# A change to a kernel

A Trainium2 kernel in raw Bass. Each change is traced through the code before it is run; then its result is given, and at the end why.

## The inputs

The reference program's inputs, by name, type and shape:

~~~text
r_dense_features: float32 [2048, 128]
ids: int32 [2048, 26]
tbl_0: float32 [1250, 128]
tbl_1: float32 [12500, 128]
tbl_2: float32 [1250, 128]
tbl_3: float32 [1250, 128]
tbl_4: float32 [125000, 128]
tbl_5: float32 [1250, 128]
tbl_6: float32 [1000, 128]
tbl_7: float32 [1000, 128]
tbl_8: float32 [1250, 128]
tbl_9: float32 [1000, 128]
tbl_10: float32 [12500, 128]
tbl_11: float32 [12500, 128]
tbl_12: float32 [1000, 128]
tbl_13: float32 [1250, 128]
tbl_14: float32 [1000, 128]
tbl_15: float32 [1000, 128]
tbl_16: float32 [1250, 128]
tbl_17: float32 [1000, 128]
tbl_18: float32 [1000, 128]
tbl_19: float32 [1250, 128]
tbl_20: float32 [1000, 128]
tbl_21: float32 [1000, 128]
tbl_22: float32 [12500, 128]
tbl_23: float32 [1250, 128]
tbl_24: float32 [12500, 128]
tbl_25: float32 [12500, 128]
W_top1: float32 [479, 512]
b_top1: float32 [512]
W_top2: float32 [512, 256]
b_top2: float32 [256]
W_top3: float32 [256, 1]
~~~

## The kernel

This version passes the check below.

~~~python
import concourse.bass as bass
from concourse import mybir
from contextlib import ExitStack
BATCH = 2048
DIM = 128
TABLE_ROWS = [1250, 12500, 1250, 1250, 125000, 1250, 1000, 1000, 1250, 1000, 12500, 12500, 1000,
              1250, 1000, 1000, 1250, 1000, 1000, 1250, 1000, 1000, 12500, 1250, 12500, 12500]
N_TABLES = len(TABLE_ROWS)
FEATURES = N_TABLES + 1
HIDDEN1 = 512
HIDDEN2 = 256
TILE = 128
N_TILES = BATCH // TILE
SLOTS = 2
GROUPS = N_TILES // SLOTS
GCOLS = SLOTS * TILE
LAST = GROUPS - 1
N_ONEHOT = 9
SMALL = min(TABLE_ROWS)
ONEHOT_TABLES = [f for f in range(N_TABLES) if TABLE_ROWS[f] == SMALL][:N_ONEHOT]
GATHERED_TABLES = [f for f in range(N_TABLES) if f not in ONEHOT_TABLES]
N_GATHERED = len(GATHERED_TABLES)
TABLE_ORDER = GATHERED_TABLES + ONEHOT_TABLES
SPLIT = N_GATHERED + 1
OH_ROWS = 8
OH_PARTS = SMALL // OH_ROWS
OH_HALVES = 1
HALF_ROWS = OH_ROWS // OH_HALVES
HALVES = N_ONEHOT * OH_HALVES
ONEHOT_BUFS = 3
EARLY_TABLES = 3
LOAD_PARTS = 112
PER_BANK = 512 // TILE
BATCH_SIZES = [min(PER_BANK, N_GATHERED - i) for i in range(0, N_GATHERED, PER_BANK)]
T_BATCHES = len(BATCH_SIZES)
EMB_SLOTS = 8
PACK = 4
GMM = TILE // PACK
CHUNK = 8
CHUNKS = GMM // CHUNK
PAIR_G = FEATURES - 1
GRAM_M = PACK * PAIR_G
ROWS = 32
LAST_M = (PACK - 1) * ROWS + PAIR_G
PER_GRAM = CHUNK * 128 // GCOLS
COPIES = -(-N_ONEHOT // 2)
BLOCK = 3
PAIR_KT = 3
BLOCKS = [(0, 0, 0), (12, 0, 78), (24, 0, 120),
          (3, 1, 0), (15, 1, 69), (18, 1, 102),
          (6, 2, 0), (9, 2, 60), (21, 2, 111)]
KT_BLOCKS = [[m for m in BLOCKS if m[1] == kt] for kt in range(PAIR_KT)]
BLOCKS.sort()
KT_ROWS = [127, 126, 126, 128]
BIAS_ROW = 126
KT1 = PAIR_KT + 1
M1 = HIDDEN1 // 128
M2 = HIDDEN2 // 128
N_MOVES = len(BLOCKS)
STORES = [(0, 12), (12, PAIR_G - 12)]
N_STORES = PACK * len(STORES)
def block_size(f):
    return min(BLOCK, PAIR_G - f), PAIR_G - f
def pair_row(f, g):
    place = [0] + [t + 1 for t in TABLE_ORDER]
    i, j = sorted((place[f], place[g + 1]))
    return i * (2 * FEATURES - i - 1) // 2 + j - i - 1
def batch_slot(n):
    slot = n % EMB_SLOTS
    return slot, sum(BATCH_SIZES[k % T_BATCHES] for k in range(slot, n + 1, EMB_SLOTS))
def bank_uses(bank, n):
    return len(range(bank, n, 2))
def batches_after(i):
    return [k for k in range(T_BATCHES) if max(0, N_ONEHOT - 1 - T_BATCHES + k) == i]
def build(nc, dense_t, ids, ids_t, tables, w1, w2, b2, w3, scratch, out):
    fp32 = mybir.dt.float32
    fp32r = mybir.dt.float32r
    i32 = mybir.dt.int32
    ALU = mybir.AluOpType
    ACT = mybir.ActivationFunctionType
    ids_v = ids.rearrange("(p t) f -> p (t f)", t=N_TILES)
    out_v = out.rearrange("(p t) o -> p (t o)", t=N_TILES)
    ctx = ExitStack()
    with ctx:
        def sb(name, shape, dt=fp32):
            return ctx.enter_context(nc.sbuf_tensor(name, shape, dt))
        def pb(name, shape):
            return ctx.enter_context(nc.psum_tensor(name, shape, fp32))
        def sem(name):
            return ctx.enter_context(nc.semaphore(name))
        def over(name, shape):
            with nc.sbuf_tensor(name + "_raw", shape, fp32) as raw:
                pass
            return raw, sb(name + "_low", shape, fp32r)
        def under(name, shape):
            return ctx2.enter_context(nc.sbuf_tensor(name, shape, fp32))
        ids_all = sb("ids_all", [128, N_TILES, N_GATHERED], i32)
        with nc.sbuf_tensor("ids_by_table", [128, GCOLS], i32) as ids_by_table:
            pass
        ids_cast = sb("ids_cast", [128, GCOLS], fp32r)
        emb = sb("emb", [128, EMB_SLOTS, PER_BANK, DIM])
        featT = sb("featT", [128, SLOTS * GMM, FEATURES, PACK])
        gram_all = sb("gram", [GRAM_M, PACK * PAIR_G * GMM])
        gram = gram_all[:, :].rearrange("p (j g k) -> p j g k", j=PACK, g=PAIR_G)
        last_gram = gram_all[0:PAIR_G, :].rearrange("f (g s) -> f g s", g=PAIR_G)
        with ExitStack() as ctx2:
            w1_last = under("w1_last", [128, KT1, HIDDEN1])
            w2_last = under("w2_last", [128, M1, HIDDEN2])
            h1_last = under("h1_last", [128, M1, GCOLS])
            feat_last = under("feat_last", [128, TILE, ROWS])
        table_high = sb("table_high", [OH_PARTS, N_ONEHOT, OH_ROWS * DIM], fp32r)
        table_raw, table_low = over("table", [OH_PARTS, N_ONEHOT, OH_ROWS * DIM])
        row_id_int = sb("row_id_int", [128, OH_ROWS], i32)
        row_id = sb("row_id", [128, OH_ROWS])
        x1 = sb("x1", [128, KT1, GCOLS])
        x1_high = sb("x1_high", [128, KT1, GCOLS], fp32r)
        x1_low = sb("x1_low", [128, KT1, GCOLS], fp32r)
        h1_high = sb("h1_high", [128, M1, GCOLS], fp32r)
        h1_low = sb("h1_low", [128, M1, GCOLS], fp32r)
        h2 = sb("h2", [128, M2, GCOLS])
        y = sb("y", [128, N_TILES])
        w1_high = sb("w1_high", [128, KT1, HIDDEN1], fp32r)
        w1_raw, w1_low = over("w1", [128, KT1, HIDDEN1])
        w2_high = sb("w2_high", [128, M1, HIDDEN2], fp32r)
        w2_raw, w2_low = over("w2", [128, M1, HIDDEN2])
        w3_sb = sb("w3_sb", [128, M2])
        b2_sb = sb("b2_sb", [128, M2])
        ident = sb("ident", [128, 128])
        ident_r = sb("ident_r", [128, 128], fp32r)
        onehot = sb("onehot", [128, ONEHOT_BUFS, HALF_ROWS, GCOLS], fp32r)
        ps_t = [pb(f"ps_t{i}", [128, PER_BANK * TILE]) for i in range(2)]
        ps_g = [pb(f"ps_g{i}", [128, CHUNK, 128]) for i in range(2)]
        ps_m = [pb(f"ps_m{i}", [128, 512]) for i in range(2)]
        ps_y = ps_m[1][:, 0:SLOTS]
        ids_loaded = sem("ids_loaded")
        ids_by_table_loaded = sem("ids_by_table_loaded")
        gathered = [sem(f"gathered{i}") for i in range(EMB_SLOTS)]
        dense_loaded = sem("dense_loaded")
        dense_copied = sem("dense_copied")
        dense_high = sem("dense_high")
        dense_low = sem("dense_low")
        vectors_loaded = sem("vectors_loaded")
        ident_ready = sem("ident_ready")
        row_ids_made = sem("row_ids_made")
        row_ids_cast = sem("row_ids_cast")
        setup_done = sem("setup_done")
        ids_casted = sem("ids_casted")
        table_loaded = [sem(f"table_loaded{i}") for i in range(N_ONEHOT)]
        table_high_made = sem("table_high_made")
        table_low_made = sem("table_low_made")
        table_in_bank = [sem(f"table_in_bank{h}") for h in range(2)]
        weights_loaded = [sem(f"weights_loaded{i}") for i in range(2)]
        weights_high_made = sem("weights_high_made")
        weights_low_made = sem("weights_low_made")
        ids_spread = sem("ids_spread")
        onehot_made = sem("onehot_made")
        onehot_used = sem("onehot_used")
        products_copied = sem("products_copied")
        transposed = sem("transposed")
        bank_copied = [sem(f"bank_copied{i}") for i in range(2)]
        gram_made = sem("gram_made")
        gram_copied = sem("gram_copied")
        last_gram_copied = [sem(f"last_gram_copied{i}") for i in range(2)]
        last_features_made = sem("last_features_made")
        gram_stored = [sem(f"gram_stored{b}") for b in range(SLOTS)]
        x1_packed = sem("x1_packed")
        x1_high_made = sem("x1_high_made")
        x1_low_made = sem("x1_low_made")
        h1_made = sem("h1_made")
        h1_high_made = sem("h1_high_made")
        h1_low_made = sem("h1_low_made")
        h2_made = sem("h2_made")
        h2_copied = sem("h2_copied")
        y_made = sem("y_made")
        y_copied = sem("y_copied")
        last_weights_loaded = sem("last_weights_loaded")
        last_x1_packed = [sem(f"last_x1_packed{kt}") for kt in range(PAIR_KT)]
        last_h1_made = sem("last_h1_made")
        last_h1_even = sem("last_h1_even")
        last_h1_odd = sem("last_h1_odd")
        last_h2_made = sem("last_h2_made")
        last_h2_even = sem("last_h2_even")
        last_h2_odd = sem("last_h2_odd")
        out_stored = sem("out_stored")
        def features(f, n, b=None):
            packs = slice(0, SLOTS * GMM) if b is None else slice(b * GMM, (b + 1) * GMM)
            return featT[:, packs, f:f + n, :].rearrange("d m f j -> d f m j")
        def last_features(f, n):
            return feat_last[:, :, f:f + n].rearrange("d s f -> d f s")
        def onehot_rows(q, i, n):
            at = i % PER_GRAM * GCOLS
            buffer = ps_g[0 if q == 0 else i // PER_GRAM % 2]
            return buffer[:, :, :].rearrange("p k n -> p (k n)")[:, at:at + n * GCOLS]
        def transposed_batch(q, b, i):
            n = (SLOTS * q + b) * T_BATCHES + i
            k = BATCH_SIZES[i]
            src = ps_t[n % 2][:, 0:k * TILE]
            if (q, b) == (LAST, 1):
                return last_features(1 + i * PER_BANK, k), src.rearrange("d (f s) -> d f s", f=k)
            return features(1 + i * PER_BANK, k, b), src.rearrange("d (f m j) -> d f m j", f=k, j=PACK)
        def tile_cols(b):
            return slice(b * TILE, (b + 1) * TILE)
        def gram_copy(b, c):
            n = b * CHUNKS + c
            src = ps_g[n % 2][0:GRAM_M, :, 0:GRAM_M].rearrange("p k (g j) -> p j g k", j=PACK)
            return gram[:, :, :, c * CHUNK:(c + 1) * CHUNK], src
        def last_gram_copy(c, s):
            at = s * GMM + c * CHUNK
            src = ps_g[c % 2][s * ROWS:s * ROWS + PAIR_G, :, s * PAIR_G:(s + 1) * PAIR_G]
            return last_gram[:, :, at:at + CHUNK], src.rearrange("f k g -> f g k")
        def last_block(f, kt, row):
            n, g = block_size(f)
            return x1[row:row + n * g, kt, tile_cols(1)], last_gram[f:f + n, f:PAIR_G, :]
        def h_bank(m):
            return ps_m[m % 2][:, 0:GCOLS]
        last_h1_banks = [ps[:, 0:TILE] for ps in ps_m + ps_t]
        last_h2_banks = [ps_g[1][:, m * CHUNK // 2, :] for m in range(M2)]
        last_y = ps_g[0][:, 0, 0:SLOTS]
        table_banks = [ps_g[1][0:OH_PARTS, h * CHUNK // 2:(h + 1) * CHUNK // 2, :].rearrange("p k n -> p (k n)")
                       for h in range(2)]
        table_halves = [slice(h * PER_BANK * TILE, (h + 1) * PER_BANK * TILE) for h in range(2)]
        weights = [(w1.rearrange("(k p) n -> p k n", p=128), w1_raw, w1_high, w1_low),
                   (w2.rearrange("(k p) n -> p k n", p=128), w2_raw, w2_high, w2_low)]
        WEIGHT_PARTS = [(0, k, k + 1) for k in range(KT1)] + [(1, k, k + 2) for k in range(0, M1, 2)]
        def weight_bank(n):
            w, first, last = WEIGHT_PARTS[n]
            return ps_m[n % 2][:, :].rearrange("p (k n) -> p k n", k=last - first)
        block = ctx.enter_context(nc.Block())
        @block.sync
        def _(sp):
            sp.dma_start(ids_all[:, :, :].rearrange("p t f -> p (t f)"), ids_v).then_inc(ids_loaded, 16)
            for i in range(N_ONEHOT):
                src = tables[ONEHOT_TABLES[i]].rearrange("(p k) d -> p (k d)", k=OH_ROWS)
                for p in (slice(0, LOAD_PARTS), slice(LOAD_PARTS, OH_PARTS)):
                    sp.dma_start(table_raw[p, i, :], src[p, :]).then_inc(table_loaded[i], 16)
            for n, (src, raw, _, _) in enumerate(weights):
                sp.dma_start(raw[:, :, :], src).then_inc(weights_loaded[n], 16)
            def store_gram(q, b):
                sp.wait_ge(gram_copied, CHUNKS * (SLOTS * q + b + 1))
                if q > 1:
                    sp.wait_ge(x1_packed, 16 * N_MOVES * (q - 1))
                for j in range(PACK):
                    for f, n in STORES:
                        sp.dma_start(scratch[q % 2, f:f + n, f:PAIR_G, b * TILE + j * GMM:b * TILE + (j + 1) * GMM],
                                     gram[f * PACK + j:(f + n - 1) * PACK + j + 1:PACK, j, f:PAIR_G, :])\
                            .then_inc(gram_stored[b], 16)
            def pack_x1(q, tiles):
                if q > 0:
                    sp.wait_ge(x1_high_made, q)
                    sp.wait_ge(x1_low_made, q)
                for b in range(tiles):
                    sp.wait_ge(gram_stored[b], 16 * N_STORES * (q + 1))
                for f, kt, row in BLOCKS:
                    n, g = block_size(f)
                    cols = slice(0, tiles * TILE)
                    sp.dma_start(x1[row:row + n * g, kt, cols], scratch[q % 2, f:f + n, f:PAIR_G, cols])\
                        .then_inc(x1_packed, 16)
            def load_dense(q):
                sp.wait_ge(dense_copied, q)
                sp.wait_ge(dense_high, q)
                sp.wait_ge(dense_low, q)
                sp.dma_start(x1[:, PAIR_KT, :], dense_t[:, q * GCOLS:(q + 1) * GCOLS]).then_inc(dense_loaded, 16)
            for q in range(LAST):
                store_gram(q, 0)
                load_dense(q + 1)
                store_gram(q, 1)
                pack_x1(q, SLOTS)
            sp.wait_ge(onehot_used, HALVES * GROUPS)
            sp.dma_start(w1_last[:, :, :], weights[0][0]).then_inc(last_weights_loaded, 16)
            sp.dma_start(w2_last[:, :, :], weights[1][0]).then_inc(last_weights_loaded, 16)
            store_gram(LAST, 0)
            pack_x1(LAST, 1)
            sp.wait_ge(last_gram_copied[0], CHUNKS)
            sp.wait_ge(last_gram_copied[1], CHUNKS)
            for move in KT_BLOCKS[0]:
                sp.dma_start(*last_block(*move)).then_inc(last_x1_packed[0], 16)
            sp.wait_ge(y_copied, GROUPS)
            sp.dma_start(out_v, y[:, :]).then_inc(out_stored, 16)
            sp.wait_ge(out_stored, 16)
        @block.gpsimd
        def _(pool):
            pool.memset(ident[:, :], 0.0).then_inc(ident_ready, 1)
            pool.wait_ge(ident_ready, 1)
            pool.affine_select(out=ident[:, :], in_=ident[:, :], compare_op=ALU.not_equal, fill=1.0,
                               base=0, pattern=[[-1, 128]], channel_multiplier=1).then_inc(ident_ready, 1)
            pool.iota(row_id_int[:, :], pattern=[[1, OH_ROWS]], base=0, channel_multiplier=OH_ROWS)\
                .then_inc(row_ids_made, 1)
            pool.wait_ge(ids_loaded, 16)
            for t in range(N_TILES):
                for i in range(T_BATCHES):
                    n = t * T_BATCHES + i
                    slot, _ = batch_slot(n)
                    if n >= EMB_SLOTS:
                        pool.wait_ge(transposed, n - EMB_SLOTS + 1)
                    for k in range(BATCH_SIZES[i]):
                        f = i * PER_BANK + k
                        pool.indirect_dma_start(
                            out=emb[:, slot, k, :], out_offset=None, in_=tables[GATHERED_TABLES[f]][:, :],
                            in_offset=bass.IndirectOffsetOnAxis(ap=ids_all[:, t, f:f + 1], axis=0),
                        ).then_inc(gathered[slot], 16)
            pool.wait_ge(x1_high_made, LAST)
            pool.wait_ge(x1_low_made, LAST)
            pool.wait_ge(last_gram_copied[0], CHUNKS)
            pool.wait_ge(last_gram_copied[1], CHUNKS)
            for move in KT_BLOCKS[2]:
                pool.dma_start(*last_block(*move)).then_inc(last_x1_packed[2], 16)
        @block.tensor
        def _(pe):
            def spread_ids(q, i):
                row = i * GROUPS + q
                nc.tensor.matmul(ps_m[i % 2][:, 0:GCOLS], ident_r[:, row:row + 1].to_broadcast([128, 128]),
                                 ids_cast[:, :], start=True, stop=True).then_inc(ids_spread, 1)
            def onehot_product(q, i):
                if q == 0:
                    pe.wait_ge(table_high_made, i + 1)
                    pe.wait_ge(table_low_made, 2 * (i + 1))
                    if i >= PER_GRAM:
                        pe.wait_ge(products_copied, (i - PER_GRAM) // 2 + 1)
                elif i in (0, PER_GRAM):
                    pe.wait_ge(gram_copied, CHUNKS * SLOTS * q - (1 if i == 0 else 0))
                elif i == 2 * PER_GRAM:
                    pe.wait_ge(products_copied, COPIES * q + 1)
                for h in range(OH_HALVES):
                    half = q * HALVES + i * OH_HALVES + h
                    pe.wait_ge(onehot_made, half + 1)
                    for k in range(HALF_ROWS):
                        r = h * HALF_ROWS + k
                        for part in (table_high, table_low):
                            last = nc.tensor.matmul(
                                onehot_rows(q, i, 1), part[:, i, r * DIM:(r + 1) * DIM],
                                onehot[0:OH_PARTS, half % ONEHOT_BUFS, k, :],
                                start=(r == 0 and part is table_high),
                                stop=(r == OH_ROWS - 1 and part is table_low))
                    last.then_inc(onehot_used, 1)
                if i + 3 < N_ONEHOT:
                    pe.wait_ge(onehot_made, q * HALVES + (i + 2) * OH_HALVES)
                    spread_ids(q, i + 3)
            def transpose_batch(q, b, i):
                n = (SLOTS * q + b) * T_BATCHES + i
                slot, count = batch_slot(n)
                pe.wait_ge(gathered[slot], 16 * count)
                if n >= 2:
                    pe.wait_ge(bank_copied[n % 2], bank_uses(n % 2, n))
                for k in range(BATCH_SIZES[i]):
                    last = nc.tensor.transpose(ps_t[n % 2][:, k * TILE:(k + 1) * TILE], emb[:, slot, k, :], ident[:, :])
                last.then_inc(transposed, 1)
            def products_and_transposes(q):
                for i in range(N_ONEHOT):
                    onehot_product(q, i)
                    for k in batches_after(i):
                        transpose_batch(q, 0, k)
            def features_ready(q, b):
                for bank in range(2):
                    pe.wait_ge(bank_copied[bank], bank_uses(bank, (SLOTS * q + b + 1) * T_BATCHES))
                if b == 0:
                    pe.wait_ge(dense_copied, q + 1)
                    pe.wait_ge(products_copied, COPIES * (q + 1))
                elif q == LAST:
                    pe.wait_ge(last_features_made, 3)
            def gram_chunk(q, b, c):
                n = b * CHUNKS + c
                if n >= 2:
                    pe.wait_ge(gram_copied, SLOTS * CHUNKS * q + n - 1)
                for k in range(CHUNK):
                    m = b * GMM + c * CHUNK + k
                    last = nc.tensor.matmul(ps_g[n % 2][0:GRAM_M, k, 0:GRAM_M],
                                            featT[:, m, 0:PAIR_G, :].rearrange("d f j -> d (f j)"),
                                            featT[:, m, 1:FEATURES, :], start=True, stop=True)
                last.then_inc(gram_made, 1)
            def last_gram_chunk(c):
                if c >= 2:
                    pe.wait_ge(last_gram_copied[0], c - 1)
                    pe.wait_ge(last_gram_copied[1], c - 1)
                else:
                    pe.wait_ge(gram_copied, SLOTS * CHUNKS * LAST + CHUNKS + c - 1)
                for k in range(CHUNK):
                    s = (c * CHUNK + k) * PACK
                    rows = feat_last[:, s:s + PACK, :].rearrange("d s f -> d (s f)")[:, 0:LAST_M]
                    last = nc.tensor.matmul(ps_g[c % 2][0:LAST_M, k, 0:GRAM_M], rows,
                                            feat_last[:, s:s + PACK, 1:FEATURES], start=True, stop=True)
                last.then_inc(gram_made, 1)
            def split_products(out, w_high, w_low, x_high, x_low, first, final):
                nc.tensor.matmul(out, w_high, x_high, start=first, stop=False)
                nc.tensor.matmul(out, w_high, x_low, start=False, stop=False)
                return nc.tensor.matmul(out, w_low, x_high, start=False, stop=final)
            def x1_ready(u):
                pe.wait_ge(x1_high_made, u + 1)
                pe.wait_ge(x1_low_made, u + 1)
                pe.wait_ge(dense_high, u + 1)
                pe.wait_ge(dense_low, u + 1)
                if u == 0:
                    pe.wait_ge(weights_high_made, len(WEIGHT_PARTS))
                    pe.wait_ge(weights_low_made, len(WEIGHT_PARTS))
            def layer1(u, m):
                if m == 1 and u > 0:
                    pe.wait_ge(y_copied, u)
                if m >= 2:
                    pe.wait_ge(h1_low_made, M1 * u + m - 1)
                for kt in range(KT1):
                    n = KT_ROWS[kt]
                    w = slice(m * 128, (m + 1) * 128)
                    last = split_products(h_bank(m), w1_high[0:n, kt, w], w1_low[0:n, kt, w],
                                          x1_high[0:n, kt, :], x1_low[0:n, kt, :], kt == 0, kt == KT1 - 1)
                last.then_inc(h1_made, 1)
            def layer2(u):
                def products(m, kts):
                    w = slice(m * 128, (m + 1) * 128)
                    for kt in kts:
                        last = split_products(h_bank(m), w2_high[:, kt, w], w2_low[:, kt, w],
                                              h1_high[:, kt, :], h1_low[:, kt, :], kt == 0, kt == M1 - 1)
                    return last
                pe.wait_ge(h1_low_made, M1 * (u + 1) - 1)
                products(0, range(M1 - 1))
                pe.wait_ge(h1_low_made, M1 * (u + 1))
                products(1, range(M1 - 1))
                for m in range(M2):
                    products(m, [M1 - 1]).then_inc(h2_made, 1)
            def layer3(u):
                pe.wait_ge(h2_copied, M2 * (u + 1))
                if u == 0:
                    pe.wait_ge(vectors_loaded, 32)
                for b in range(SLOTS):
                    for kt in range(M2):
                        last = nc.tensor.matmul(ps_y[:, b:b + 1], h2[:, kt, tile_cols(b)], w3_sb[:, kt:kt + 1],
                                                start=(kt == 0), stop=(kt == M2 - 1))
                last.then_inc(y_made, 1)
            def last_layer1(b, kts):
                for kt in kts:
                    if kt < PAIR_KT and b == 1:
                        pe.wait_ge(last_x1_packed[kt], 16 * len(KT_BLOCKS[kt]))
                    n = KT_ROWS[kt]
                    for m in range(M1):
                        last = nc.tensor.matmul(last_h1_banks[m], w1_last[0:n, kt, m * 128:(m + 1) * 128],
                                                x1[0:n, kt, tile_cols(b)], start=(kt == PAIR_KT), stop=(kt == PAIR_KT - 1))
                        if kt == PAIR_KT - 1:
                            last.then_inc(last_h1_made, 1)
            def last_layer2(b):
                for kt in range(M1):
                    if b == 0:
                        pe.wait_ge(last_h1_odd, kt + 1)
                    elif kt % 2 == 0:
                        pe.wait_ge(last_h1_even, kt // 2 + 1)
                    else:
                        pe.wait_ge(last_h1_odd, M1 + kt // 2 + 1)
                    for m in range(M2):
                        last = nc.tensor.matmul(last_h2_banks[m], w2_last[:, kt, m * 128:(m + 1) * 128],
                                                h1_last[:, kt, tile_cols(b)], start=(kt == 0), stop=(kt == M1 - 1))
                        if kt == M1 - 1:
                            last.then_inc(last_h2_made, 1)
            def last_layer3(b):
                pe.wait_ge(last_h2_even, b + 1)
                pe.wait_ge(last_h2_odd, b + 1)
                for kt in range(M2):
                    last = nc.tensor.matmul(last_y[:, b:b + 1], h2[:, kt, tile_cols(b)], w3_sb[:, kt:kt + 1],
                                            start=(kt == 0), stop=(kt == M2 - 1))
                return last
            def first_tile(q):
                products_and_transposes(q)
                if q > 1:
                    layer3(q - 2)
                transpose_batch(q, 1, 0)
                features_ready(q, 0)
                for c in range(CHUNKS):
                    gram_chunk(q, 0, c)
                transpose_batch(q, 1, 1)
            pe.wait_ge(ids_casted, 1)
            pe.wait_ge(setup_done, 2)
            for i in range(2):
                spread_ids(0, i)
            pe.wait_ge(row_ids_cast, 1)
            pe.wait_ge(onehot_made, OH_HALVES)
            spread_ids(0, 2)
            for q in range(LAST):
                first_tile(q)
                if q > 0:
                    x1_ready(q - 1)
                for m in range(M1):
                    if q > 0:
                        layer1(q - 1, m)
                    if 2 + m < T_BATCHES:
                        transpose_batch(q, 1, 2 + m)
                if q > 0:
                    layer2(q - 1)
                features_ready(q, 1)
                for c in range(CHUNKS):
                    gram_chunk(q, 1, c)
                    if c == 0:
                        if q > 0:
                            pe.wait_ge(h2_copied, M2 * q)
                        else:
                            pe.wait_ge(weights_low_made, len(WEIGHT_PARTS))
                        for i in range(2):
                            spread_ids(q + 1, i)
                    if c == 2:
                        pe.wait_ge(onehot_made, (q + 1) * HALVES + OH_HALVES)
                        spread_ids(q + 1, 2)
            first_tile(LAST)
            x1_ready(LAST - 1)
            for m in range(M1):
                layer1(LAST - 1, m)
                if m == 1:
                    transpose_batch(LAST, 1, 2)
            layer2(LAST - 1)
            transpose_batch(LAST, 1, 3)
            layer3(LAST - 1)
            pe.wait_ge(last_weights_loaded, 32)
            pe.wait_ge(dense_loaded, 16 * GROUPS)
            pe.wait_ge(x1_packed, 16 * N_MOVES * GROUPS)
            pe.wait_ge(y_copied, LAST)
            for bank in range(2):
                pe.wait_ge(bank_copied[bank], bank_uses(bank, N_TILES * T_BATCHES - 1))
            last_layer1(0, [PAIR_KT] + list(range(PAIR_KT)))
            pe.wait_ge(last_h1_odd, M1)
            transpose_batch(LAST, 1, 4)
            features_ready(LAST, 1)
            for c in range(CHUNKS):
                last_gram_chunk(c)
            pe.wait_ge(last_gram_copied[0], CHUNKS)
            pe.wait_ge(last_gram_copied[1], CHUNKS)
            last_layer2(0)
            last_layer1(1, [PAIR_KT])
            last_layer3(0)
            last_layer1(1, range(PAIR_KT))
            last_layer2(1)
            last_layer3(1).then_inc(y_made, 1)
        @block.vector
        def _(dve):
            def make_half(q, i, h):
                half = q * HALVES + i * OH_HALVES + h
                dve.wait_ge(ids_spread, N_ONEHOT * q + i + 1)
                if half >= ONEHOT_BUFS:
                    dve.wait_ge(onehot_used, half - ONEHOT_BUFS + 1)
                shape = [128, HALF_ROWS, GCOLS]
                rows = row_id[:, h * HALF_ROWS:(h + 1) * HALF_ROWS]
                nc.vector.tensor_tensor(
                    onehot[:, half % ONEHOT_BUFS, :, :], ps_m[i % 2][:, 0:GCOLS].unsqueeze(1).to_broadcast(shape),
                    rows.unsqueeze(2).to_broadcast(shape), ALU.is_equal).then_inc(onehot_made, 1)
            def make_halves(q, first, last):
                for n in range(first, last):
                    make_half(q, n // OH_HALVES, n % OH_HALVES)
            def copy_transposes(q, i):
                n = (SLOTS * q + 1) * T_BATCHES + i
                dve.wait_ge(transposed, n + 1)
                nc.vector.tensor_copy(*transposed_batch(q, 1, i)).then_inc(bank_copied[n % 2], 1)
            def copy_last_gram(c):
                dve.wait_ge(gram_made, SLOTS * CHUNKS * LAST + CHUNKS + c + 1)
                if c == 0:
                    dve.wait_ge(gram_stored[0], 16 * N_STORES * GROUPS)
                for s in range(PACK // 2, PACK):
                    last = nc.vector.tensor_copy(*last_gram_copy(c, s))
                last.then_inc(last_gram_copied[1], 1)
            def split_x1(q):
                dve.wait_ge(x1_high_made, q + 1)
                at = slice(0, 128), slice(0, PAIR_KT)
                nc.vector.tensor_sub(x1_low[at], x1[at], x1_high[at].bitcast(fp32)).then_inc(x1_low_made, 1)
            def split_dense(q):
                dve.wait_ge(dense_high, q + 1)
                nc.vector.tensor_sub(x1_low[:, PAIR_KT, :], x1[:, PAIR_KT, :],
                                     x1_high[:, PAIR_KT, :].bitcast(fp32)).then_inc(dense_low, 1)
            def split_h1(u, m):
                dve.wait_ge(h1_high_made, M1 * u + m + 1)
                nc.vector.scalar_tensor_tensor(
                    h1_low[:, m, :], h_bank(m), 0.0, h1_high[:, m, :].bitcast(fp32),
                    op0=ALU.max, op1=ALU.subtract).then_inc(h1_low_made, 1)
            def split_weights(n):
                w, first, last = WEIGHT_PARTS[n]
                dve.wait_ge(weights_high_made, n + 1)
                _, _, high, low = weights[w]
                k = slice(first, last)
                nc.vector.tensor_sub(low[:, k, :], weight_bank(n), high[:, k, :].bitcast(fp32))\
                    .then_inc(weights_low_made, 1)
            dve.wait_ge(row_ids_made, 1)
            nc.vector.tensor_copy(row_id[:, :], row_id_int[:, :]).then_inc(row_ids_cast, 1)
            nc.vector.memset(x1[96:128, 0:PAIR_KT, :], 1.0).then_inc(setup_done, 1)
            dve.wait_ge(ident_ready, 2)
            nc.vector.tensor_copy(ident_r[:, :], ident[:, :]).then_inc(setup_done, 1)
            dve.wait_ge(ids_by_table_loaded, 16)
            nc.vector.tensor_copy(ids_cast[:, :], ids_by_table[:, :]).then_inc(ids_casted, 1)
            dve.wait_ge(row_ids_cast, 1)
            make_halves(0, 0, OH_HALVES)
            for i in range(N_ONEHOT):
                for h, part in enumerate(table_halves):
                    dve.wait_ge(table_in_bank[h], i + 1)
                    nc.vector.tensor_sub(table_low[:, i, part], table_banks[h],
                                         table_high[:, i, part].bitcast(fp32)).then_inc(table_low_made, 1)
                if i + 1 < N_ONEHOT:
                    make_halves(0, (i + 1) * OH_HALVES, (i + 2) * OH_HALVES)
            for q in range(GROUPS):
                if q > 0:
                    make_halves(q, ONEHOT_BUFS, HALVES)
                if q == LAST:
                    dve.wait_ge(onehot_used, HALVES * GROUPS)
                    nc.vector.memset(feat_last[:, :, FEATURES:ROWS], 0.0).then_inc(last_features_made, 1)
                copy_transposes(q, 0)
                if q > 0:
                    split_x1(q - 1)
                copy_transposes(q, 1)
                if q == LAST:
                    continue
                if q == 0:
                    split_weights(0)
                for m in range(M1):
                    if q > 0:
                        split_h1(q - 1, m)
                    if 2 + m < T_BATCHES:
                        copy_transposes(q, 2 + m)
                    if q == 0:
                        split_weights(m + 1)
                if q == 0:
                    split_weights(M1 + 1)
                split_dense(q)
                make_halves(q + 1, 0, ONEHOT_BUFS)
            for m in range(M1):
                split_h1(LAST - 1, m)
                if m == 1:
                    copy_transposes(LAST, 2)
            def last_relu1(b, m):
                dve.wait_ge(last_h1_made, b * M1 + m + 1)
                nc.vector.tensor_scalar(h1_last[:, m, tile_cols(b)], last_h1_banks[m], 0.0, None, op0=ALU.max)\
                    .then_inc(last_h1_odd, 1)
            copy_transposes(LAST, 3)
            for m in range(M1):
                last_relu1(0, m)
            copy_transposes(LAST, 4)
            for c in range(CHUNKS):
                copy_last_gram(c)
            dve.wait_ge(vectors_loaded, 32)
            for b in range(SLOTS):
                if b == 1:
                    for m in range(1, M1, 2):
                        last_relu1(b, m)
                dve.wait_ge(last_h2_made, b * M2 + 2)
                nc.vector.tensor_scalar(h2[:, 1, tile_cols(b)], last_h2_banks[1], b2_sb[:, 1:2], 0.0,
                                        op0=ALU.add, op1=ALU.max).then_inc(last_h2_odd, 1)
        @block.scalar
        def _(act):
            act.dma_start(ids_by_table[:, :], ids_t).then_inc(ids_by_table_loaded, 16)
            act.dma_start(x1[:, PAIR_KT, :], dense_t[:, 0:GCOLS]).then_inc(dense_loaded, 16)
            with nc.allow_non_contiguous_dma(reason="512 values, once"):
                act.dma_start(b2_sb[:, :], b2.rearrange("(m p) -> p m", p=128)).then_inc(vectors_loaded, 16)
                act.dma_start(w3_sb[:, :], w3.rearrange("(m p) o -> p (m o)", p=128)).then_inc(vectors_loaded, 16)
            def split_table(i):
                act.wait_ge(table_loaded[i], 32)
                nc.scalar.activation(table_high[:, i, :], table_raw[:, i, :], ACT.Copy)\
                    .then_inc(table_high_made, 1)
                for h, part in enumerate(table_halves):
                    if i > 0:
                        act.wait_ge(table_low_made, 2 * (i - 1) + h + 1)
                    nc.scalar.activation(table_banks[h], table_raw[:, i, part], ACT.Copy)\
                        .then_inc(table_in_bank[h], 1)
            for i in range(EARLY_TABLES):
                split_table(i)
            def copy_products(q, j):
                n = min(2, N_ONEHOT - 2 * j)
                act.wait_ge(onehot_used, HALVES * q + OH_HALVES * (2 * j + n))
                nc.scalar.activation(
                    features(SPLIT + 2 * j, n),
                    onehot_rows(q, 2 * j, n).rearrange("d (f m j) -> d f m j", f=n, j=PACK),
                    ACT.Copy).then_inc(products_copied, 1)
            def copy_transposes(q, i):
                n = SLOTS * q * T_BATCHES + i
                act.wait_ge(transposed, n + 1)
                nc.scalar.activation(*transposed_batch(q, 0, i), ACT.Copy).then_inc(bank_copied[n % 2], 1)
            def copy_first_half(q):
                act.wait_ge(dense_loaded, 16 * (q + 1))
                nc.scalar.activation(featT[:, :, 0, :].rearrange("d (b k) j -> d b k j", b=SLOTS),
                                     x1[:, PAIR_KT, :].rearrange("d (b j k) -> d b k j", b=SLOTS, j=PACK),
                                     ACT.Copy).then_inc(dense_copied, 1)
                for i in range(N_ONEHOT):
                    if q == 0 and EARLY_TABLES + i < N_ONEHOT:
                        split_table(EARLY_TABLES + i)
                    if i % 2 == 1 or i == N_ONEHOT - 1:
                        copy_products(q, i // 2)
                    for k in batches_after(i):
                        copy_transposes(q, k)
            def copy_gram(q, b, c):
                act.wait_ge(gram_made, CHUNKS * (SLOTS * q + b) + c + 1)
                if c == 0 and (q, b) != (0, 0):
                    act.wait_ge(gram_stored[1 - b], 16 * N_STORES * (q + b))
                dst, src = gram_copy(b, c)
                nc.scalar.activation(dst, src, ACT.Copy).then_inc(gram_copied, 1)
            def copy_last_gram(c):
                act.wait_ge(gram_made, SLOTS * CHUNKS * LAST + CHUNKS + c + 1)
                if c == 0:
                    act.wait_ge(gram_stored[0], 16 * N_STORES * GROUPS)
                for s in range(PACK // 2):
                    last = nc.scalar.activation(*last_gram_copy(c, s), ACT.Copy)
                last.then_inc(last_gram_copied[0], 1)
            def split_x1(q):
                act.wait_ge(x1_packed, 16 * N_MOVES * (q + 1))
                at = slice(0, 128), slice(0, PAIR_KT)
                nc.scalar.activation(x1_high[at], x1[at], ACT.Copy).then_inc(x1_high_made, 1)
            def split_dense():
                nc.scalar.activation(x1_high[:, PAIR_KT, :], x1[:, PAIR_KT, :], ACT.Copy).then_inc(dense_high, 1)
            def relu1(u):
                for m in range(M1):
                    act.wait_ge(h1_made, M1 * u + m + 1)
                    nc.scalar.activation(h1_high[:, m, :], h_bank(m), ACT.Relu).then_inc(h1_high_made, 1)
            def relu2(u):
                for m in range(M2):
                    act.wait_ge(h2_made, M2 * u + m + 1)
                    nc.scalar.activation(h2[:, m, :], h_bank(m), ACT.Relu, bias=b2_sb[:, m:m + 1])\
                        .then_inc(h2_copied, 1)
            def copy_scores(u):
                act.wait_ge(y_made, u + 1)
                nc.scalar.activation(y[:, SLOTS * u:SLOTS * (u + 1)], ps_y, ACT.Copy).then_inc(y_copied, 1)
            def split_weights(n):
                w, first, last = WEIGHT_PARTS[n]
                act.wait_ge(weights_loaded[w], 16)
                _, raw, high, _ = weights[w]
                k = slice(first, last)
                if n < 2:
                    act.wait_ge(onehot_made, HALVES)
                else:
                    act.wait_ge(weights_low_made, n - 1)
                nc.scalar.activation(weight_bank(n), raw[:, k, :], ACT.Copy)
                nc.scalar.activation(high[:, k, :], raw[:, k, :], ACT.Copy)\
                    .then_inc(weights_high_made, 1)
            for q in range(GROUPS):
                copy_first_half(q)
                if q > 0:
                    split_x1(q - 1)
                if q > 1:
                    copy_scores(q - 2)
                for c in range(CHUNKS):
                    copy_gram(q, 0, c)
                if q == LAST:
                    continue
                if q == 0:
                    for n in range(len(WEIGHT_PARTS)):
                        split_weights(n)
                else:
                    relu1(q - 1)
                split_dense()
                if q == 1:
                    act.wait_ge(vectors_loaded, 32)
                if q > 0:
                    relu2(q - 1)
                for c in range(CHUNKS):
                    copy_gram(q, 1, c)
            relu1(LAST - 1)
            relu2(LAST - 1)
            copy_scores(LAST - 1)
            act.wait_ge(onehot_used, HALVES * GROUPS)
            act.wait_ge(dense_copied, GROUPS)
            act.wait_ge(products_copied, COPIES * GROUPS)
            for f, n in ((0, 1), (SPLIT, N_ONEHOT)):
                nc.scalar.activation(last_features(f, n).rearrange("d f (m j) -> d f m j", j=PACK), features(f, n, 1),
                                     ACT.Copy).then_inc(last_features_made, 1)
            for c in range(CHUNKS):
                copy_last_gram(c)
            act.wait_ge(x1_low_made, LAST)
            act.wait_ge(last_gram_copied[0], CHUNKS)
            act.wait_ge(last_gram_copied[1], CHUNKS)
            for move in KT_BLOCKS[1]:
                act.dma_start(*last_block(*move)).then_inc(last_x1_packed[1], 16)
            for b in range(SLOTS):
                for m in range(0, M1, 2) if b == 1 else []:
                    act.wait_ge(last_h1_made, b * M1 + m + 1)
                    nc.scalar.activation(h1_last[:, m, tile_cols(b)], last_h1_banks[m], ACT.Relu)\
                        .then_inc(last_h1_even, 1)
                act.wait_ge(last_h2_made, b * M2 + 1)
                nc.scalar.activation(h2[:, 0, tile_cols(b)], last_h2_banks[0], ACT.Relu, bias=b2_sb[:, 0:1])\
                    .then_inc(last_h2_even, 1)
            act.wait_ge(y_made, GROUPS)
            nc.scalar.activation(y[:, SLOTS * LAST:], last_y, ACT.Copy).then_inc(y_copied, 1)
def w1_rows(a, b1, np):
    rows = np.zeros((KT1, 128, HIDDEN1), a.dtype)
    for f0, kt, row in BLOCKS:
        n, g = block_size(f0)
        for f in range(f0, f0 + n):
            for k in range(f, PAIR_G):
                rows[kt, row + (f - f0) * g + k - f0] = a[pair_row(f, k)]
    rows[0, BIAS_ROW] = b1
    rows[PAIR_KT] = a[FEATURES * (FEATURES - 1) // 2:]
    return rows.reshape(KT1 * 128, HIDDEN1)
def kernel(**inputs):
    import numpy as _np
    import concourse.bacc as _bacc
    from concourse import mybir as _mybir
    from concourse.bass_utils import run_bass_kernel_spmd as _run
    nc = _bacc.Bacc("TRN2", target_bir_lowering=False, num_devices=1)
    by_tile = _np.asarray(inputs["r_dense_features"]).reshape(TILE, N_TILES, DIM).transpose(2, 1, 0)
    inputs["dense_t"] = by_tile.reshape(DIM, BATCH)
    in_packs = _np.arange(TILE).reshape(PACK, GMM).T.reshape(TILE)
    inputs["ids"] = _np.asarray(inputs["ids"]).reshape(TILE, N_TILES, N_TABLES)[in_packs].reshape(BATCH, N_TABLES)
    by_table = inputs["ids"].reshape(TILE, GROUPS, SLOTS, N_TABLES).transpose(3, 1, 2, 0)
    inputs["ids_t"] = by_table[(ONEHOT_TABLES + GATHERED_TABLES)[:128 // GROUPS]].reshape(128, GCOLS)
    names = ["dense_t", "ids", "ids_t"] + [f"tbl_{f}" for f in range(N_TABLES)]
    names += ["W_top1", "W_top2", "b_top2", "W_top3"]
    arrays, args = {}, {}
    for name in names:
        a = inputs[name]
        if name == "ids":
            a = a[:, GATHERED_TABLES]
        if name == "W_top1":
            a = w1_rows(_np.asarray(a), _np.asarray(inputs["b_top1"]), _np)
        a = _np.ascontiguousarray(a)
        arrays[f"in_{name}_dram"] = a
        args[name] = nc.dram_tensor(f"in_{name}_dram", a.shape, _mybir.dt.from_np(a.dtype), kind="ExternalInput").ap()
    out = nc.dram_tensor("out_0_dram", (BATCH, 1), _mybir.dt.float32, kind="ExternalOutput").ap()
    scratch = nc.dram_tensor("gram_dram", (2, PAIR_G, PAIR_G, GCOLS), _mybir.dt.float32, kind="Internal").ap()
    build(nc, args["dense_t"], args["ids"], args["ids_t"], [args[f"tbl_{f}"] for f in range(N_TABLES)],
          args["W_top1"], args["W_top2"], args["b_top2"], args["W_top3"], scratch, out)
    r = _run(nc, [arrays], core_ids=[0])
    return r.results[0]["out_0_dram"]
~~~

## The check

Each version is built for the chip and then run in the instruction-level simulator with its race detector on. The run must end, and the outputs must be finite and agree with the reference within bounds. A version can fail by a data race, a semaphore race, a deadlock, NaN or inf, wrong values, a read of memory that it has not written, or a refusal by the build. The simulator fills memory that was never written with NaN and refuses most reads of bytes that still belong to an earlier tile.

## Change 1, to the kernel above

~~~diff
--- before.py
+++ after.py
@@ -159,7 +159,7 @@
         transposed = sem("transposed")
         bank_copied = [sem(f"bank_copied{i}") for i in range(2)]
         gram_made = sem("gram_made")
-        gram_copied = sem("gram_copied")
+        gram_copied = [sem(f"gram_copied{i}") for i in range(2)]
         last_gram_copied = [sem(f"last_gram_copied{i}") for i in range(2)]
         last_features_made = sem("last_features_made")
         gram_stored = [sem(f"gram_stored{b}") for b in range(SLOTS)]
@@ -236,7 +236,8 @@
             for n, (src, raw, _, _) in enumerate(weights):
                 sp.dma_start(raw[:, :, :], src).then_inc(weights_loaded[n], 16)
             def store_gram(q, b):
-                sp.wait_ge(gram_copied, CHUNKS * (SLOTS * q + b + 1))
+                for by in range(2):
+                    sp.wait_ge(gram_copied[by], CHUNKS // 2 * (SLOTS * q + b + 1))
                 if q > 1:
                     sp.wait_ge(x1_packed, 16 * N_MOVES * (q - 1))
                 for j in range(PACK):
@@ -317,7 +318,7 @@
                     if i >= PER_GRAM:
                         pe.wait_ge(products_copied, (i - PER_GRAM) // 2 + 1)
                 elif i in (0, PER_GRAM):
-                    pe.wait_ge(gram_copied, CHUNKS * SLOTS * q - (1 if i == 0 else 0))
+                    pe.wait_ge(gram_copied[i // PER_GRAM], CHUNKS // 2 * SLOTS * q)
                 elif i == 2 * PER_GRAM:
                     pe.wait_ge(products_copied, COPIES * q + 1)
                 for h in range(OH_HALVES):
@@ -360,7 +361,7 @@
             def gram_chunk(q, b, c):
                 n = b * CHUNKS + c
                 if n >= 2:
-                    pe.wait_ge(gram_copied, SLOTS * CHUNKS * q + n - 1)
+                    pe.wait_ge(gram_copied[n % 2], CHUNKS // 2 * SLOTS * q + n // 2)
                 for k in range(CHUNK):
                     m = b * GMM + c * CHUNK + k
                     last = nc.tensor.matmul(ps_g[n % 2][0:GRAM_M, k, 0:GRAM_M],
@@ -372,7 +373,7 @@
                     pe.wait_ge(last_gram_copied[0], c - 1)
                     pe.wait_ge(last_gram_copied[1], c - 1)
                 else:
-                    pe.wait_ge(gram_copied, SLOTS * CHUNKS * LAST + CHUNKS + c - 1)
+                    pe.wait_ge(gram_copied[c], CHUNKS // 2 * (SLOTS * LAST + 1))
                 for k in range(CHUNK):
                     s = (c * CHUNK + k) * PACK
                     rows = feat_last[:, s:s + PACK, :].rearrange("d s f -> d (s f)")[:, 0:LAST_M]
@@ -542,6 +543,11 @@
                 n = (SLOTS * q + 1) * T_BATCHES + i
                 dve.wait_ge(transposed, n + 1)
                 nc.vector.tensor_copy(*transposed_batch(q, 1, i)).then_inc(bank_copied[n % 2], 1)
+            def copy_gram(q, b, c):
+                dve.wait_ge(gram_made, CHUNKS * (SLOTS * q + b) + c + 1)
+                if c == 1 and (q, b) != (0, 0):
+                    dve.wait_ge(gram_stored[1 - b], 16 * N_STORES * (q + b))
+                nc.vector.tensor_copy(*gram_copy(b, c)).then_inc(gram_copied[1], 1)
             def copy_last_gram(c):
                 dve.wait_ge(gram_made, SLOTS * CHUNKS * LAST + CHUNKS + c + 1)
                 if c == 0:
@@ -592,8 +598,10 @@
                     dve.wait_ge(onehot_used, HALVES * GROUPS)
                     nc.vector.memset(feat_last[:, :, FEATURES:ROWS], 0.0).then_inc(last_features_made, 1)
                 copy_transposes(q, 0)
+                copy_gram(q, 0, 1)
                 if q > 0:
                     split_x1(q - 1)
+                copy_gram(q, 0, 3)
                 copy_transposes(q, 1)
                 if q == LAST:
                     continue
@@ -609,7 +617,11 @@
                 if q == 0:
                     split_weights(M1 + 1)
                 split_dense(q)
-                make_halves(q + 1, 0, ONEHOT_BUFS)
+                make_halves(q + 1, 0, 1)
+                copy_gram(q, 1, 1)
+                make_halves(q + 1, 1, 2)
+                copy_gram(q, 1, 3)
+                make_halves(q + 1, 2, ONEHOT_BUFS)
             for m in range(M1):
                 split_h1(LAST - 1, m)
                 if m == 1:
@@ -678,7 +690,7 @@
                 if c == 0 and (q, b) != (0, 0):
                     act.wait_ge(gram_stored[1 - b], 16 * N_STORES * (q + b))
                 dst, src = gram_copy(b, c)
-                nc.scalar.activation(dst, src, ACT.Copy).then_inc(gram_copied, 1)
+                nc.scalar.activation(dst, src, ACT.Copy).then_inc(gram_copied[0], 1)
             def copy_last_gram(c):
                 act.wait_ge(gram_made, SLOTS * CHUNKS * LAST + CHUNKS + c + 1)
                 if c == 0:
@@ -718,11 +730,11 @@
                     .then_inc(weights_high_made, 1)
             for q in range(GROUPS):
                 copy_first_half(q)
-                if q > 0:
-                    split_x1(q - 1)
                 if q > 1:
                     copy_scores(q - 2)
-                for c in range(CHUNKS):
+                for c in range(0, CHUNKS, 2):
+                    if q > 0 and c == 2:
+                        split_x1(q - 1)
                     copy_gram(q, 0, c)
                 if q == LAST:
                     continue
@@ -736,7 +748,7 @@
                     act.wait_ge(vectors_loaded, 32)
                 if q > 0:
                     relu2(q - 1)
-                for c in range(CHUNKS):
+                for c in range(0, CHUNKS, 2):
                     copy_gram(q, 1, c)
             relu1(LAST - 1)
             relu2(LAST - 1)
~~~

### Trace

1. Hunks in order.
 - `gram_copied` becomes two semaphores.
 - `store_gram` waits for both.
 - `onehot_product` at i = 0 and i = 4 waits on `gram_copied[0]` and `[1]`.
 - `gram_chunk` and `last_gram_chunk` wait on the semaphore of their own bank, `ps_g[n % 2]`.
 - VectorE gets `copy_gram` for chunks 1 and 3, writing `gram` and reading `ps_g[1]`.
 - VectorE calls it between `copy_transposes`, `split_x1` and `make_halves`.
 - ScalarE increments `gram_copied[0]` and copies only chunks 0 and 2; its `split_x1` moves between them, after `copy_scores`.

2. Constants. GMM = 32, CHUNKS = 4, GROUPS = 8, LAST = 7, N_STORES = 8, PER_GRAM = 4. N_GATHERED = 17 gives T_BATCHES = 5. Each copying engine makes two copies per (q, b), so each new semaphore gains 4 per group. `store_gram(q, b)` waits for 2·(2q+b+1): 2 at (0,0), 14 at (3,0), 30 at (7,0). These equal the increments issued through that tile on each side.

3. Does `gram_chunk` overwrite an uncopied bank? At q = 0, n = 2 waits for `gram_copied[0]` >= 1 (chunk 0 copied), n = 3 for `[1]` >= 1 (chunk 1), n = 7 for `[1]` >= 3 (chunks 1, 3, 5). At q = 3 the base is 12, and n = 4 asks for 14, meaning chunks 0 and 2 of that group. For n = 0 and 1 the bank held one-hot products, and `pe.wait_ge(products_copied, COPIES * (q + 1))` covers them. `last_gram_chunk` for c < 2 asks for 2·15 = 30, the last copy in each bank.

4. One-hot products at q > 0: i = 0..3 use `ps_g[0]` after `gram_copied[0]` >= 4q, i = 4..7 use `ps_g[1]` after `[1]` >= 4q, and i = 8 has its products wait. Each bank is empty of Gram data by then. ScalarE and VectorE Gram copies are in different banks, so these two reads do not collide.

5. Is the new copy legal? VectorE reads fp32 PSUM and writes fp32 SBUF with the same views ScalarE used. One PSUM input is allowed. Its `gram` columns are c*8..c*8+7, disjoint from ScalarE's.

6. Is `gram` overwritten before its store reads it? For c == 1 VectorE waits for `gram_stored[1 - b]` >= 128·(q+b): 128 of `[0]` at (0,1), 384 of `[1]` at (3,0). Chunk 3 follows on the same engine behind that wait. This closes for both engines.

7. Can the new VectorE order deadlock? In group q > 0: `copy_gram(q,0,1)` needs PE chunk 1, and the earlier store needs only copies of group q-1. `split_x1(q-1)` needs ScalarE's `split_x1`, which follows its chunk 0 and the packing of q-1. `copy_gram(q,0,3)` needs PE chunk 3, whose wait was met by VectorE's chunk 1. PE then issues transpose (q,1,1), which VectorE copies next. For tile 1, `make_halves(q+1,0,1)` needs `spread_ids(q+1,0)`, issued after PE chunk 0. PE chunk 1 precedes VectorE's copy 1, the c == 2 wait on `onehot_made` is met by that first half, and chunk 3 needs only `[1]` >= 4q+3. No cycle appears; at q = 7 the first-tile part has the same order and ends with `copy_transposes(7,1)`.

8. Does the moved ScalarE `split_x1` leave its data safe? It still waits for `x1_packed` 144·(q+1), and SP repacks only after both `x1_high_made` and `x1_low_made`. `copy_scores(q - 2)`, now ahead of `split_x1`, needs `layer3(q - 2)`, which PE issues before the Gram chunks. Neither loses a wait.

9. The removed ScalarE copies of chunks 1 and 3 also carried `act.wait_ge(gram_made, ...)`. What rested on the wait for chunk 3 of tile 1? The next ScalarE work is `copy_first_half(q+1)`, which begins with `dense_loaded` and then writes `featT[:, :, 0, :]` over all 64 packs. PE chunk (q,1,3) reads `featT[:, m, 0:PAIR_G, :]` for m = 32+24+k, packs 56..63, feature 0 included.

10. Take q = 0. Before the change ScalarE's last copy waited for `gram_made` >= 8, so every Gram read of `featT` was complete. Now its last copy is `copy_gram(0,1,2)`, waiting for 7. The next wait is `dense_loaded` >= 32. That load is issued by `load_dense(1)`, between `store_gram(0,0)` and `store_gram(0,1)`, and its waits are `dense_copied`, `dense_high` and `dense_low` >= 1. VectorE issues `split_dense(0)` before `copy_gram(0,1,1)`, so that chain does not contain chunk (0,1,3) either.

11. Does some PE order close it? Chunk 3 comes after chunk 2 on PE, behind a wait for `onehot_made`, `spread_ids(1,2)` and `gram_copied[1]` >= 3. ScalarE is released by chunk 2's increment to 7, and nothing on its side waits for the eighth. Its dense copy can run while PE is before or inside chunk 3. The write to packs 56..63, feature 0, and the stationary read are unordered. The same gap recurs for q = 1..6.

12. Other writers of `featT`: `copy_products` waits for `onehot_used` of the new group, and both `copy_transposes` wait for `transposed`. PE issues those after chunk 3, and the Trainium skill's TensorE page says matmuls complete in program order, so they are ordered. Only the dense copy is exposed. It comes after `copy_gram(q,0,2)` too, but the tile-1 waits cover tile 0's chunk 3.

13. Weighing: counts, banks and progress hold. The fault is the lost ordering between `gram_chunk(q,1,3)` reading feature 0 and ScalarE's dense copy for group q+1. It is met first at the end of group 0; wrong Gram values could follow, but the race detector should report the unordered pair first. The forecast is a data race on `featT`.

Verdict before the run: it fails with a data race (chance of passing: 4 in 100).

### Result

The version failed with a data race.

~~~text
RaceCondition: Single-core race (core 0)
WRITE(featT) without proper synchronization with prior op READ(featT) which is PE instruction #247, but this WRITE is only synchronized with PE instructions through #245.
Prior Instruction I-1600 :  PE Matmult wait:S[gram_copied1]>=3 out=[dt.float32@ps_g1_set:[[1024, 104], [1, 104]]] in=[dt.float32@featT_set+6052:[[6912, 128], [1, 104]], dt.float32@featT_set+6048:[[6912, 128], [1, 104]]] start_tensor_calc=True stop_tensor_calc=True tile_size=(128, 128) tile_position=(0, 0) 
Current Instruction I-5063 : ACT Activation wait:S[dense_loaded]>=32 out=[dt.float32@featT_set:[[6912, 128], [108, 64], [1, 4]]] in=[dt.float32@x1_set+768:[[1024, 128], [128, 2], [1, 32], [32, 4]], 0, 1, 0] func=ActivationFunctionType.Copy  update:S[dense_copied]++1
~~~

## Trying a fix

Steps 9 to 11 found this: `gram_copied1>=3` and offset 6048 (108 × 56) mark PE #247 as `gram_chunk(0, 1, 3)`, while ScalarE's write at `dense_loaded>=32` is ordered only through #245. `copy_first_half` must itself wait for `gram_made`, keeping the copies split between engines.

~~~diff
--- before.py
+++ after.py
@@ -676,4 +676,6 @@
             def copy_first_half(q):
                 act.wait_ge(dense_loaded, 16 * (q + 1))
+                if q > 0:
+                    act.wait_ge(gram_made, CHUNKS * SLOTS * q)
                 nc.scalar.activation(featT[:, :, 0, :].rearrange("d (b k) j -> d b k j", b=SLOTS),
                                      x1[:, PAIR_KT, :].rearrange("d (b j k) -> d b k j", b=SLOTS, j=PACK),
~~~

At q = 1 the dense copy now waits for eight Gram chunks, and at q = 7 for 56, so every prior read of `featT` precedes it. The risk is a cycle: PE chunk 3 needs VectorE's chunk 1 copy, which needs `spread_ids(q + 1, 0)` and a store of tile 0, none behind the next dense copy. Bank counts and `gram` stores also close. A second hidden race is the remaining risk, and looks small. Chance of passing: 91 in 100.

The patched version passed the check.

The pass confirms the order and the absence of a cycle in the simulator; the patched version was not run on a chip. The patch cures the fault and keeps the split copies. It gives up the overlap of the next group's dense copy with the last Gram chunk of tile 1. The same wait could stand after ScalarE's tile-1 `copy_gram` loop.

## Why change 1 failed

The rule is that engines are independent and that unsynchronized access to one memory is a hazard, as the Trainium skill's architecture overview says. A write must be ordered after the last read of its bytes. In the passing kernel ScalarE's own `copy_gram(q, 1, 3)` supplied that order by its wait on `gram_made`. A chip is exposed too: the next group's dense values could enter this group's Gram products. No chip run shows it.

The trace in hindsight. The forecast was right, and by the reported cause. Step 9 decided it by asking what rested on ScalarE's removed wait for chunk 3; steps 10 and 11 followed the chain.

The three wait values of step 2 hold when recounted: 2·1, 2·7 and 2·15. Its gain of 4 per group is false for group 7, where each new semaphore gains only 2, because tile 1 goes through `copy_last_gram`. The waits ask for no more than 30, so they are met.

Step 3 is false in one detail. It says that for n = 0 and 1 the bank held one-hot products, but at q = 0 all products go to `ps_g[0]` and `ps_g[1]` held the table values of `table_banks`. Their reads by VectorE are covered by `pe.wait_ge(table_low_made, 2 * (i + 1))` in `onehot_product`, so the conclusion of the step stands.

Step 7 is too narrow where it says that the earlier store needs only copies of group q-1. SP issues `store_gram(q - 1, 1)` behind the three dense waits of `load_dense(q)`, and from group 2 on a store also waits for `x1_packed`. Those waits ask only for work that precedes `copy_gram(q, 0, 1)`, so no cycle follows. The pass of the patched version settles the doubts closed in steps 3, 4, 6 and 7 for the simulator.

To carry over. When copies move from one engine to another, list every wait that leaves the first engine and check which of its later reads, writes and semaphore increments relied on that wait. Here it was a later write to the producer's input.
